# A change to a kernel

A Trainium2 kernel in Tile for eight cores. Each change is traced through the code before it is run; then its result is given, and at the end why.

## The inputs

From the reference program:

~~~python
kernel_name = 'mk_xattn_ffn_d1_seqx_r2_866993'
~~~

The reference program's inputs, by name, type and shape, before any split over the cores:

~~~text
x: bfloat16 [8, 512, 512]
ctx_1024: bfloat16 [8, 77, 512]
L0_xattn_Wq: bfloat16 [512, 512]
L0_xattn_bq: bfloat16 [512]
L0_xattn_Wk: bfloat16 [512, 512]
L0_xattn_bk: bfloat16 [512]
L0_xattn_Wv: bfloat16 [512, 512]
L0_xattn_bv: bfloat16 [512]
L0_ffn_W_qkv: bfloat16 [512, 1536]
L0_ffn_b_qkv: bfloat16 [1536]
L0_ffn_W_gate: bfloat16 [512, 8]
L0_ffn_b_gate: bfloat16 [8]
L0_ffn_W_experts: bfloat16 [8, 512, 512]
L0_ffn_b_experts: bfloat16 [8, 512]
~~~

## The kernel

This version passes the check below. Parts that the changes do not touch are left out, as marked.

~~~python
import concourse.bass as bass
from concourse import mybir
from concourse.libnrt import (
    PhysicalAddress,
    get_dma_mask_from_physical,
    logical_to_physical_core_id,
)
from concourse.masks import make_identity
BF = mybir.dt.bfloat16
F32 = mybir.dt.float32
ACT = mybir.ActivationFunctionType
OP = mybir.AluOpType
AX = mybir.AxisListType
ENG = mybir.EngineType
GROUP = [list(range(8))]
CORES = ("core_a", "core_b", "hbm")
# ... lines 17 to 23 stand in the diff
    mx = wk.tile([128, 1], F32, name="fmx", bufs=1)
    pr = wk.tile([128, S], BF, name="fpr", bufs=1)
    pT = wk.tile([128, 4, 128], BF, name="fpT", bufs=1)
    ri = wk.tile([128, 1], F32, name="fri", bufs=1)
    with tc.For_i(0, 4, 1) as qt, tc.For_i(0, 4, 1) as g:
        for j in range(4):
            sc = psum.tile([128, S], F32, name="fsc", tag="sc")
            tp = psum.tile([128, 4, 128], BF, name="ftp", tag="po0")
            po = psum.tile([128, 33], F32, name="fpo", tag="po1")
            nc.vector.tensor_scalar(qm[:], q2T[:, bass.ds(g, 1), bass.ds(qt * 128, 128)].squeeze(1), blk[:, j : j + 1], None, OP.mult)
            nc.tensor.matmul(sc[:], qm[:], k2T[:, bass.ds(g, 1), :].squeeze(1), start=True, stop=True)
            nc.vector.tensor_reduce(mx[:], sc[:], axis=AX.X, op=OP.max)
            nc.vector.tensor_scalar(mx[:], mx[:], -scale, None, OP.mult)
            nc.scalar.activation(pr[:], sc[:], ACT.Exp, bias=mx[:], scale=scale)
            for kt in range(4):
                nc.tensor.transpose(tp[:, kt, :], pr[:, kt * 128 : (kt + 1) * 128], ident[:])
            nc.vector.tensor_copy(pT[:], tp[:])
            for kt in range(4):
                nc.tensor.matmul(
                    po[:], pT[:, kt, :], vaug[:, kt, bass.ds(g * 4 + j, 1), :].squeeze(1), start=(kt == 0), stop=(kt == 3)
                )
            nc.vector.reciprocal(ri[:], po[:, 32:33])
            nc.vector.tensor_scalar(
                att[:, bass.ds(qt, 1), bass.ds(g * 128 + j * 32, 32)].squeeze(1), po[:, 0:32], ri[:], None, OP.mult
            )
def kernel(tc, ins, outs):
    nc = tc.nc
    out = outs[0]
    x_d = ins["x"][0]
    ext_d = ins["ctx_1024"][0]
    def wt(ap):
        return ap.rearrange("(t p) f -> p t f", p=128)
    with (
        tc.sbuf_pool(name="const", bufs=1) as cst,
        tc.sbuf_pool(name="wts", bufs=1) as wp,
        tc.sbuf_pool(name="act", bufs=1) as ap_,
        tc.sbuf_pool(name="work", bufs=2) as wk,
        tc.sbuf_pool(name="es", bufs=3) as esp,
# ... lines 62 to 71 stand in the diff
        wg = wp.tile([128, 4, NE], BF, name="wg")
        we = wp.tile([128, NE, 4, D], BF, name="we")
        rows = wp.tile([12, 128], BF, name="rows")
        bvb = cst.tile([128, D], BF, name="bvb")
        bv2b = cst.tile([128, D], BF, name="bv2b")
        bgb = cst.tile([128, NE], BF, name="bgb")
# ... lines 78 to 89 stand in the diff
        wqkv_d = wt(ins["L0_ffn_W_qkv"][:, :])
        for j in (2, 1, 0):
            nc.sync.dma_start(out=wqkv[:, :, j * D : (j + 1) * D], in_=wqkv_d[:, :, j * D : (j + 1) * D])
        nc.sync.dma_start(out=bv2b[:], in_=ins["L0_ffn_b_qkv"][2 * D : 3 * D].partition_broadcast(128))
        nc.sync.dma_start(out=bex[:], in_=ins["L0_ffn_b_experts"][:, :])
        for e in range(NE):
            nc.sync.dma_start(out=we[:, e], in_=wt(ins["L0_ffn_W_experts"][e]))
        zt = cst.tile([128, S], BF, name="zt")
        nc.vector.memset(zt[:], 0.0)
        negh = cst.tile([128, 4], F32, name="negh")
        nc.vector.memset(negh[:], -0.5)
        iota8 = cst.tile([128, NE], F32, name="iota8")
        nc.gpsimd.iota(iota8[:], pattern=[[1, NE]], base=0, channel_multiplier=0, allow_small_or_imprecise_dtypes=True)
        blk = cst.tile([128, 4], F32, name="blk")
        nc.gpsimd.memset(blk[:], 1.0)
        nc.gpsimd.affine_select(
            out=blk[:], in_=blk[:], pattern=[[-32, 4]], base=0, channel_multiplier=1, compare_op=OP.is_ge, fill=0.0
        )
        nc.gpsimd.affine_select(
            out=blk[:], in_=blk[:], pattern=[[32, 4]], base=31, channel_multiplier=-1, compare_op=OP.is_ge, fill=0.0
# ... lines 110 to 115 stand in the diff
        xb = ap_.tile([128, 4, D], BF, name="xb", tag="xb")
        x1 = ap_.tile([128, 4, D], BF, name="x1")
        h = ap_.tile([128, 4, D], BF, name="h", tag="h")
        hT = ap_.tile([128, 4, S], BF, name="hT")
        h2 = ap_.tile([128, 4, D], BF, name="h2")
        h2T = ap_.tile([128, 4, S], BF, name="h2T")
        x1b = ap_.tile([128, 4, D], BF, name="x1b", tag="xb")
# ... lines 123 to 129 stand in the diff
        with tc.manual_schedule(engines={ENG.PE, ENG.Activation, ENG.DVE, ENG.Pool}):
            with tc.psum_pool(name="psA", bufs=1) as psA:
                def tpt():
# ... lines 133 to 152 stand in the diff
                def rstd(q):
                    nc.gpsimd.tensor_tensor(rs[:, q], sd[:, q], negh[:, q], OP.pow)
                def norm(t):
                    nc.vector.tensor_scalar(
# ... lines 157 to 162 stand in the diff
                    tp = tpt()
                    for c in range(4):
                        nc.tensor.transpose(tp[:, c, :], src[:, t, c * 128 : (c + 1) * 128], ident[:])
                    if dve:
# ... lines 167 to 287 stand in the diff
                for t in range(4):
                    nc.gpsimd.tensor_tensor(xb[:, t, :], x[:, t, :], bvb[:], OP.add)
                def x1_mm(t):
                    px = mmt()
                    nc.tensor.matmul(px[:], dg[:, t, :], vtok[:, t, :], start=True, stop=False)
                    nc.tensor.matmul(px[:], eT[:, t, :], vext[:], start=False, stop=True)
                    return px
                def x1_ev(t, px):
                    nc.vector.scalar_tensor_tensor(
                        x1[:, t, :], px[:], rr[:, t : t + 1], xb[:, t, :], OP.mult, OP.add,
                        accum_out=xs[:, t : t + 1],
                    )
                def x1_stat(t):
                    nc.vector.tensor_scalar(xs[:, t : t + 1], xs[:, t : t + 1], -1.0 / D, None, OP.mult)
                    jk = wk.tile([128, D], BF, name="jk")
                    nc.scalar.activation(
                        jk[:], x1[:, t, :], ACT.Square, bias=xs[:, t : t + 1], accum_out=sq[:, t : t + 1]
                    )
                def x1_var(t):
                    nc.vector.tensor_scalar(sd[:, t : t + 1], sq[:, t : t + 1], 1.0 / D, EPS, OP.mult, OP.add)
                def x1_norm(t):
                    nc.vector.tensor_scalar(
                        h2[:, t, :], x1[:, t, :], xs[:, t : t + 1], rs[:, t : t + 1], OP.add, OP.mult
                    )
                def x1_bn(t):
                    nc.vector.bn_stats(st[:, t, :], x1[:, t, :])
                def x1_bn_norm(t):
                    nc.vector.tensor_scalar(
                        h2[:, t, :], x1[:, t, :], mv[:, t, 0:1], rs[:, t : t + 1], OP.subtract, OP.mult
                    )
                def gate_mm(i):
                    pg = psA.tile([128, 2, NE], F32, name="pg", tag="ss", bufs=2)
# ... lines 320 to 326 left out
                def gate_ev(i, pg):
                    nc.vector.tensor_tensor(
                        lg[:, 2 * i : 2 * i + 2, :], pg[:], bgb[:].unsqueeze(1).to_broadcast([128, 2, NE]), OP.add
                    )
                def v_ops(pool, t, eng):
                    cell = {}
                    def mm(a):
                        if a == 0:
                            cell["pv"] = pool.tile(
                                [128, D], F32, name="pv2", tag="mm" if pool is psA else "pm", bufs=4 if pool is psA else 2
                            )
                        nc.tensor.matmul(
                            cell["pv"][:], h2T[:, a, t * 128 : (t + 1) * 128], wqkv[:, a, 2 * D :],
                            start=(a == 0), stop=(a == 3),
                        )
                        if a == 3:
                            src = cell["pv"][:].rearrange("p (h d) -> p h d", d=32)
                            if eng is nc.scalar:
                                eng.copy(vaug[:, t, :, 0:32], src)
                            else:
                                eng.tensor_copy(vaug[:, t, :, 0:32], src)
                    return [(lambda a=a: mm(a)) for a in range(4)]
                mq = wk.tile([128, 2, 4], F32, name="mq", bufs=1)
                def qk_ops(pool, c, j, lo=0, hi=S):
                    cell = {}
                    def mm(a):
                        if a == 0:
                            cell["pq"] = pool.tile(
                                [128, S], F32, name="pq2", tag="mm" if pool is psA else "pm", bufs=4 if pool is psA else 2
                            )
                        pq = cell["pq"]
                        nc.tensor.matmul(
                            pq[:, lo:hi], wqkv[:, a, j * D + c * 128 : j * D + (c + 1) * 128], h2T[:, a, lo:hi],
                            start=(a == 0), stop=(a == 3),
                        )
                        if a == 3 and pool is not psA:
                            qk_ev(c, j, pq, lo, hi)
                    return cell, [(lambda a=a: mm(a)) for a in range(4)]
                def qk_ev_act(c, j, pq, lo, hi):
                    nc.scalar.activation(
                        (q2T, k2T)[j][:, c, lo:hi], pq[:, lo:hi], ACT.Identity, bias=bT[:, 4 + 4 * j + c : 5 + 4 * j + c]
                    )
                def qk_ev(c, j, pq, lo, hi):
                    nc.vector.tensor_scalar(
                        (q2T, k2T)[j][:, c, lo:hi], pq[:, lo:hi], bT[:, 4 + 4 * j + c : 5 + 4 * j + c], None, OP.add
                    )
                def qk_abs(c, j):
                    nc.vector.tensor_reduce(
                        mq[:, j, c : c + 1], (q2T, k2T)[j][:, c, :], axis=AX.X, op=OP.max, apply_absolute_value=True
                    )
                pe_ = mmt()
# ... lines 378 to 436 stand in the diff
                    cell, fs = qk_ops(psA, 0, j, 256, 512)
                    for f in fs:
                        f()
                    qk_ev(0, j, cell["pq"], 256, 512)
                gate_ev(0, pg0)
                gate_ev(1, pg1)
                for t in range(4):
                    nc.gpsimd.tensor_tensor(x1b[:, t, :], x1[:, t, :], bv2b[:], OP.add)
            m8 = wk.tile([128, 4, NE], F32, name="m8", bufs=1)
            i8 = wk.tile([128, 4, NE], mybir.dt.uint32, name="i8", bufs=1)
            i8f = wk.tile([128, 4, 2], F32, name="i8f", bufs=1)
            ge = wk.tile([128, 4, NE], F32, name="ge", bufs=1)
            gs = wk.tile([128, 4], F32, name="gs", bufs=1)
            k0 = wk.tile([128, 4, NE], F32, name="k0", bufs=1)
            k1 = wk.tile([128, 4, NE], F32, name="k1", bufs=1)
            comb = wk.tile([128, 4, NE], BF, name="comb", bufs=1)
            for t in range(4):
                nc.vector.max(m8[:, t, :], lg[:, t, :])
            nc.vector.tensor_tensor(ge[:], lg[:], m8[:, :, 0:1].to_broadcast([128, 4, NE]), OP.subtract)
# ... lines 456 to 458 left out
            iob = iota8[:].unsqueeze(1).to_broadcast([128, 4, NE])
            nc.vector.tensor_tensor(k0[:], iob, i8f[:, :, 0:1].to_broadcast([128, 4, NE]), OP.is_equal)
            nc.vector.tensor_tensor(k1[:], iob, i8f[:, :, 1:2].to_broadcast([128, 4, NE]), OP.is_equal)
            nc.vector.tensor_tensor(k0[:], k0[:], k1[:], OP.add)
            def gate_exp():
                nc.scalar.activation(ge[:], ge[:], ACT.Exp)
            def gate_comb():
                nc.vector.tensor_reduce(gs[:], ge[:], axis=AX.X, op=OP.add)
                nc.vector.reciprocal(gs[:], gs[:])
                nc.vector.tensor_tensor(k0[:], k0[:], ge[:], OP.mult)
                nc.vector.tensor_tensor(comb[:], k0[:], gs[:].unsqueeze(2).to_broadcast([128, 4, NE]), OP.mult)
            def gate_rest(pool):
                tp = pool.tile([128, 4, 128], BF, name="ctp", tag="pm", bufs=2)
                for t in range(4):
                    nc.tensor.transpose(tp[:NE, t, :], comb[:, t, :], ident[:])
                nc.vector.tensor_copy(cT[:], tp[:NE])
                cdram = nc.dram_tensor("cdram", [NE, S], BF)
                nc.sync.dma_start(out=cdram[:, :], in_=cT[:].rearrange("e t s -> e (t s)"))
                nc.sync.dma_start(
                    out=cb[:],
                    in_=cdram[:, :].rearrange("e s -> (e s)").partition_broadcast(128).rearrange("p (e s) -> p e s", e=NE),
                )
            def hs_ev(e):
                nc.vector.tensor_tensor(hs[:, e], h2T[:], cb[:, e, :].unsqueeze(1).to_broadcast([128, 4, S]), OP.mult)
            recv = [ap_.tile([128, 8, D], BF, name=f"recv{t}") for t in range(4)]
            stage = [ap_.tile([128, D], BF, name=f"stage{t}") for t in range(4)]
            scale = 1.0 / (32.0**0.5)
            with tc.psum_pool(name="psB", bufs=1, reuse_waits="tile") as psB:
                state = {"pm": {}}
                def moe_pm(t):
                    if t not in state["pm"]:
                        state["pm"][t] = psB.tile([128, D], F32, name="pm", tag="pm", bufs=2)
                    return state["pm"][t]
                def moe_ops(t, lo=0, hi=D):
                    def bias():
                        nc.tensor.matmul(moe_pm(t)[:, lo:hi], cT[:, t, :], bex[:, lo:hi], start=True, stop=False)
                    def mm(e, a):
                        nc.tensor.matmul(
                            moe_pm(t)[:, lo:hi], hs[:, e, a, t * 128 : (t + 1) * 128], we[:, e, a, lo:hi],
                            start=False, stop=(e == NE - 1 and a == 3),
                        )
                    return [bias] + [(lambda e=e, a=a: mm(e, a)) for e in range(NE) for a in range(4)]
# ... lines 501 to 509 stand in the diff
                        f()
                    done[0] = min(len(fill), done[0] + n)
                def guard(pb_ap):
                    mp = wk.tile([128, 4], F32, name="mp", bufs=1)
                    mp4 = wk.tile([128, 4, 4], F32, name="mp4", bufs=1)
                    nc.vector.tensor_tensor(mp[:], mq[:, 0, :], mq[:, 1, :], OP.mult)
                    nc.vector.tensor_tensor(
                        mp4[:], mp[:].unsqueeze(2).to_broadcast([128, 4, 4]),
                        blk[:].unsqueeze(1).to_broadcast([128, 4, 4]), OP.mult,
                    )
                    pb = pb_ap
                    nc.tensor.matmul(
                        pb, ones[:], mp4[:].rearrange("p a b -> p (a b)"), start=False, stop=True, skip_group_check=True
                    )
                    fl = wk.tile([1, 1], F32, name="fl", bufs=1)
                    nc.vector.tensor_reduce(fl[:], pb, axis=AX.X, op=OP.max)
                    nc.vector.tensor_scalar(flag[:], fl[:], BOUND / scale, None, OP.is_le)
# ... lines 527 to 535 stand in the diff
                            nc.tensor.matmul(
                                po[qt // 2][:, qt % 2, j, :], es[:, j, qt * 128 : (qt + 1) * 128],
                                vaug[:, kt, 4 * g + j, :],
                                start=(kt == 0 and j == 0 and qt % 2 == 0), stop=(kt == 3), skip_group_check=True,
                            )
                def po_ev(g, po):
                    for i in range(2):
                        ri = wk.tile([128, 2, 4], F32, name="ri")
                        nc.vector.reciprocal(ri[:], po[i][:, :, :, 32])
                        nc.vector.tensor_tensor(
                            att[:, 2 * i : 2 * i + 2, g * 128 : (g + 1) * 128].rearrange("p u (j d) -> p u j d", d=32),
                            po[i][:, :, :, 0:32], ri[:].unsqueeze(3).to_broadcast([128, 2, 4, 32]), OP.mult,
                        )
                for r, (g, kt) in enumerate(units):
                    sc = psB.tile([128, 4, S], F32, name="sc", tag="sc")
                    es = esp.tile([128, 4, S], BF, name="es")
# ... lines 552 to 556 left out
                    for u in range(2):
                        nc.scalar.activation(
                            es[:, 2 * u : 2 * u + 2, :], sc[:, 2 * u : 2 * u + 2, :], ACT.Exp, scale=scale
                        )
                    if r == 0:
                        gate_exp()
                    if pend:
                        av(*pend, 2, 4)
                        if pend[1] == 3:
                            po_ev(pend[0], pend[3])
# ... lines 567 to 579 stand in the diff
                    if r == 14:
                        guard(pot[1][0:1, 264:280])
                    av(g, kt, es, po, 0, 2)
                    pend = (g, kt, es, po)
                av(*pend, 2, 4)
# ... lines 585 to 591 stand in the diff
                            dst = logical_to_physical_core_id(arm.logical - me, arm.node_id_4, trn_type="TRN2")
                            if me:
                                pa = PhysicalAddress.from_phys(dst, node_id=arm.node_id_4)
                                cc.remote_dma(
                                    recv[t][:, me, lo:hi], stage[t][:, lo:hi], remote_sem=cc.sems[i], pid=pa.pnc,
                                    routing_id=pa.rid, dma_engine_mask=get_dma_mask_from_physical(arm.pa.phys, dst),
                                )
                            else:
                                cc.wait_entry_barrier(synchronizes=[recv[t][:, :, lo:hi]])
# ... lines 601 to 606 left out
                                nc.sync.dma_start(out=rows_t[:, 0, :], in_=stage[t][:, lo:hi])
                                cc.wait_inc(cc.sems[i], n, acquire=[recv[t][:, :, lo:hi]])
                                nc.sync.dma_start(out=rows_t[:, 1:, :], in_=recv[t][:, 1:, lo:hi])
                    safe = nc.values_load(
                        flag[:], min_val=0, max_val=1,
                        skip_runtime_bounds_check_because="the flag is the result of a comparison",
# ... lines 613 to 627 stand in the diff
                                state["pm"].pop(3, None)
                                for f in moe_ops(3, lo, hi):
                                    f()
                                send(3 + k, 3, lo, hi)
~~~

## The check

Each version is built for the chip and then run in the instruction-level simulator with its race detector on. The run must end, and the outputs must be finite and agree with the reference within bounds. A version can fail by a data race, a semaphore race, a deadlock, NaN or inf, wrong values, a read of memory that it has not written, or a refusal by the build. The simulator fills memory that was never written with NaN and refuses most reads of bytes that still belong to an earlier tile. Tile gives a tile its slot at its first write; tiles of one tag take their slots in the order in which the code first writes them, while other ready work may be reordered; a deadlock over slots is found when the kernel is built.

## Change 1, to the kernel above

~~~diff
--- before.py
+++ after.py
@@ -17,7 +17,7 @@
 D, S, E, H, NE = 512, 512, 77, 16, 8
 EPS = 1e-5
 def input_shard_spec():
-    return {"x": (CORES, None, None), "ctx_1024": (CORES, None, None)}
+    return {"x": (CORES, None, None), "ctx_1024": (CORES, None, None), "L0_xattn_Wk": (CORES, None)}
 BOUND = 60.0
 def fallback(tc, nc, psum, wk, att, q2T, k2T, vaug, blk, ident, scale):
     qm = wk.tile([128, 128], BF, name="fqm", bufs=1)
@@ -62,10 +62,8 @@
     ):
         x = ap_.tile([128, 4, D], BF, name="x")
         xr = wt(x_d)
-        for t in range(4):
-            (nc.scalar if t == 1 else nc.sync).dma_start(out=x[:, t, :], in_=xr[:, t, :])
         wq = wp.tile([128, 4, D], BF, name="wq")
-        wkk = wp.tile([128, 4, D], BF, name="wkk")
+        wks = wp.tile([64, D], BF, name="wks")
         ext = wp.tile([E, D], BF, name="ext")
         wv = wp.tile([128, 4, D], BF, name="wv")
         wqkv = wp.tile([128, 4, 3 * D], BF, name="wqkv")
@@ -78,12 +76,16 @@
         bex = cst.tile([NE, D], BF, name="bex")
         ident = cst.tile([128, 128], BF, name="ident")
         make_identity(nc, ident[:])
-        nc.sync.dma_start(out=wq[:], in_=wt(ins["L0_xattn_Wq"][:, :]))
         nc.gpsimd.dma_start(out=rows[0:4, :], in_=ins["L0_xattn_bq"][:].rearrange("(a b) -> a b", b=128))
+        wq_d = wt(ins["L0_xattn_Wq"][:, :])
+        nc.sync.dma_start(out=wks[:], in_=ins["L0_xattn_Wk"][:, :])
+        for a in range(4):
+            (nc.scalar if a == 1 else nc.sync).dma_start(out=wq[:, a, :], in_=wq_d[:, a, :])
+        for t in range(4):
+            nc.sync.dma_start(out=x[:, t, :], in_=xr[:, t, :])
         nc.gpsimd.dma_start(out=rows[4:12, :], in_=ins["L0_ffn_b_qkv"][0 : 2 * D].rearrange("(a b) -> a b", b=128))
-        nc.sync.dma_start(out=wkk[:], in_=wt(ins["L0_xattn_Wk"][:, :]))
+        nc.sync.dma_start(out=wv[:], in_=wt(ins["L0_xattn_Wv"][:, :]))
         nc.sync.dma_start(out=ext[:], in_=ext_d)
-        nc.sync.dma_start(out=wv[:], in_=wt(ins["L0_xattn_Wv"][:, :]))
         nc.sync.dma_start(out=bvb[:], in_=ins["L0_xattn_bv"][:].partition_broadcast(128))
         nc.sync.dma_start(out=wg[:], in_=wt(ins["L0_ffn_W_gate"][:, :]))
         nc.sync.dma_start(out=bgb[:], in_=ins["L0_ffn_b_gate"][:].partition_broadcast(128))
@@ -110,6 +112,13 @@
         )
         ones = cst.tile([128, 1], F32, name="ones")
         nc.gpsimd.memset(ones[:], 1.0)
+        one1 = cst.tile([1, 1], BF, name="one1")
+        nc.gpsimd.memset(one1[:], 1.0)
+        mine = wp.tile([128, 5, 64], BF, name="mine")
+        nc.gpsimd.memset(mine[:, 4, :], 0.0)
+        every = wp.tile([128, 5, 8, 64], BF, name="every")
+        epst = cst.tile([128, 1], F32, name="epst")
+        nc.gpsimd.memset(epst[:], EPS)
         vaug = ap_.tile([128, 4, H, 33], BF, name="vaug")
         nc.gpsimd.memset(vaug[:, :, :, 32:33], 1.0)
         dmy = cst.tile([128, 1], F32, name="dmy")
@@ -123,7 +132,7 @@
         att = ap_.tile([128, 4, D], BF, name="att", tag="vtok")
         q2T = ap_.tile([128, 4, S], BF, name="q2T", tag="qT")
         k2T = ap_.tile([128, 4, S], BF, name="k2T", tag="h")
-        hs = ap_.tile([128, NE, 4, S], BF, name="hs")
+        hs = ap_.tile([128, NE, 4, S], BF, name="hs", tag="hs")
         cb = ap_.tile([128, NE, S], BF, name="cb")
         cT = wk.tile([NE, 4, 128], BF, name="cT", bufs=1)
         flag = wk.tile([1, 1], mybir.dt.int32, name="flag", bufs=1)
@@ -133,20 +142,21 @@
                     return psA.tile([128, 4, 128], BF, name="tp", tag="tp", bufs=2)
                 def mmt():
                     return psA.tile([128, S], F32, name="mm", tag="mm", bufs=4)
-                nc.scalar.activation(dmy[:], negh[:, 0:1], ACT.Exp)
-                wu = mmt()
-                for i in range(9):
-                    nc.tensor.matmul(wu[:], zt[:, :128], zt[:], start=True, stop=True)
+                nc.scalar.activation(dmy[:], epst[:], ACT.Sqrt)
                 st = wk.tile([128, 4, 6], F32, name="st", bufs=1)
                 mv = wk.tile([128, 4, 2], F32, name="mv", bufs=1)
                 sd = wk.tile([128, 4], F32, name="sd", bufs=1)
-                xm = wk.tile([128, 1], F32, name="xm", bufs=1)
                 rs = wk.tile([128, 4], F32, name="rs", bufs=1)
-                wkT = wp.tile([128, 4, D], BF, name="wkT")
                 extT = wp.tile([128, 4, E], BF, name="extT")
                 bT = cst.tile([128, 12], F32, name="bT")
+                bqT = cst.tile([128, 4], BF, name="bqT")
                 def bn(t):
                     nc.vector.bn_stats(st[:, t, :], x[:, t, :])
+                def agg1(t):
+                    nc.vector.bn_aggr(mv[:, t, :], st[:, t, :])
+                    nc.scalar.activation(sd[:, t : t + 1], mv[:, t, 1:2], ACT.Sqrt, bias=epst[:])
+                def rec(t):
+                    nc.vector.reciprocal(rs[:, t : t + 1], sd[:, t : t + 1])
                 def agg(t):
                     nc.vector.bn_aggr(mv[:, t, :], st[:, t, :])
                     nc.vector.tensor_scalar(sd[:, t : t + 1], mv[:, t, 1:2], EPS, None, OP.add)
@@ -157,6 +167,7 @@
                         h[:, t, :], x[:, t, :], mv[:, t, 0:1], rs[:, t : t + 1], OP.subtract, OP.mult
                     )
                 def warm(n):
+                    wu = mmt()
                     for _ in range(n):
                         nc.tensor.matmul(wu[:], zt[:, :128], zt[:], start=True, stop=True)
                 def transp(src, dstT, t, dve=False):
@@ -167,121 +178,130 @@
                         nc.vector.tensor_copy(dstT[:, :, t * 128 : (t + 1) * 128], tp[:])
                     else:
                         nc.scalar.copy(dstT[:, :, t * 128 : (t + 1) * 128], tp[:])
-                def wk_tr(hh):
+                warm(8)
+                wqT = ap_.tile([128, 4, D], BF, name="wqT", tag="vtok")
+                wkT = wp.tile([128, 4, 64], BF, name="wkT")
+                tp = tpt()
+                for hh in range(4):
+                    nc.tensor.transpose(tp[:, hh, :64], wks[:, hh * 128 : (hh + 1) * 128], ident[:64, :64])
+                nc.vector.tensor_copy(wkT[:], tp[:, :, :64])
+                for a in range(4):
+                    tp = tpt()
+                    for hh in range(4):
+                        nc.tensor.transpose(tp[:, hh, :], wq[:, a, hh * 128 : (hh + 1) * 128], ident[:])
+                    if a % 2 == 0:
+                        nc.vector.tensor_copy(wqT[:, :, a * 128 : (a + 1) * 128], tp[:])
+                    else:
+                        nc.scalar.copy(wqT[:, :, a * 128 : (a + 1) * 128], tp[:])
+                tpb = psA.tile([128, 12], BF, name="tpb", tag="ss", bufs=2)
+                nc.tensor.transpose(tpb[:, 0:4], rows[0:4, :], ident[:4, :4])
+                nc.vector.tensor_copy(bqT[:], tpb[:, 0:4])
+                pb_ = psA.tile([1, 64], F32, name="pb_", tag="ss", bufs=2)
+                for hh in range(4):
+                    nc.tensor.matmul(pb_[:], bqT[:, hh : hh + 1], wkT[:, hh, :], start=(hh == 0), stop=(hh == 3))
+                nc.vector.tensor_copy(mine[0:1, 4, :], pb_[:])
+                pm_ = psA.tile([128, 4, 64], F32, name="pm_", tag="mm", bufs=4)
+                for a in range(4):
+                    for hh in range(4):
+                        nc.tensor.matmul(
+                            pm_[:, a, :], wqT[:, hh, a * 128 : (a + 1) * 128], wkT[:, hh, :],
+                            start=(hh == 0), stop=(hh == 3),
+                        )
+                nc.scalar.copy(mine[:, 0:4, :], pm_[:])
+                vext = wk.tile([E, D], BF, name="vext", bufs=1)
+                vtok = ap_.tile([128, 4, D], BF, name="vtok", tag="vtok")
+                def v_tok(t, dve=False):
+                    pv = mmt()
+                    for a in range(4):
+                        nc.tensor.matmul(
+                            pv[:], hT[:, a, t * 128 : (t + 1) * 128], wv[:, a, :], start=(a == 0), stop=(a == 3)
+                        )
+                    (nc.vector.tensor_copy if dve else nc.scalar.copy)(vtok[:, t, :], pv[:])
+                with tc.collective(replica_groups=GROUP, shared_outs=[every[:]], sems=1) as cc0:
+                    cc0.remote_dma_broadcast_einops(every[:], mine[:], remote_sem=cc0.sems[0], repeat="R p a j -> S p a R j")
+                    bn(0)
+                    bn(1)
+                    agg1(0)
+                    agg1(1)
+                    bn(2)
+                    rec(0)
+                    norm(0)
+                    agg1(2)
+                    transp(h, hT, 0)
+                    bn(3)
+                    rec(1)
+                    norm(1)
+                    agg1(3)
+                    transp(h, hT, 1)
+                    rec(2)
+                    norm(2)
+                    nc.scalar.activation(dmy[:], sd[:, 3:4], ACT.Exp, scale=0.0)
+                    v_tok(0)
+                    transp(h, hT, 2, dve=True)
+                    rec(3)
+                    norm(3)
+                    transp(h, hT, 3, dve=True)
+                    v_tok(1)
                     tp = tpt()
                     for a in range(4):
-                        nc.tensor.transpose(tp[:, a, :], wkk[:, a, hh * 128 : (hh + 1) * 128], ident[:])
-                    nc.scalar.copy(wkT[:, hh, :], tp[:].rearrange("p a b -> p (a b)"))
-                bn(0)
-                jk = wk.tile([128, D], BF, name="jk")
-                nc.scalar.activation(jk[:], x[:, 1, :], ACT.Copy, accum_out=xm[:])
-                nc.scalar.activation(mv[:, 1, 0:1], xm[:], ACT.Copy, scale=1.0 / D)
-                nc.scalar.activation(xm[:], xm[:], ACT.Copy, scale=-1.0 / D)
-                jk = wk.tile([128, D], BF, name="jk")
-                nc.scalar.activation(jk[:], x[:, 1, :], ACT.Square, bias=xm[:], accum_out=mv[:, 1, 1:2])
-                nc.scalar.activation(sd[:, 1:2], mv[:, 1, 1:2], ACT.Copy, scale=1.0 / D, bias=EPS)
-                bn(2)
-                agg(0)
-                rstd(slice(0, 1))
-                bn(3)
-                agg(2)
-                rstd(slice(2, 3))
-                norm(0)
-                transp(h, hT, 0)
-                rstd(slice(1, 2))
-                agg(3)
-                rstd(slice(3, 4))
-                norm(2)
-                warm(1)
-                transp(h, hT, 2)
-                norm(1)
-                transp(h, hT, 1)
-                norm(3)
-                warm(1)
-                tpb = psA.tile([128, 12], BF, name="tpb", tag="ss", bufs=2)
-                nc.tensor.transpose(tpb[:], rows[:], ident[:12, :12])
-                transp(h, hT, 3, dve=True)
-                nc.vector.tensor_copy(bT[:], tpb[:])
-                kx = wk.tile([128, 4, E], BF, name="kx", bufs=1)
-                qT = ap_.tile([128, 4, S], BF, name="qT", tag="qT")
+                        nc.tensor.transpose(tp[:, a, :E], ext[:, a * 128 : (a + 1) * 128], ident[:E, :E])
+                    nc.vector.tensor_copy(extT[:], tp[:, :, :E])
+                    tpb2 = psA.tile([128, 12], BF, name="tpb2", tag="ss", bufs=2)
+                    nc.tensor.transpose(tpb2[:], rows[:], ident[:12, :12])
+                    nc.vector.tensor_copy(bT[:], tpb2[:])
+                    cc0.wait_inc(cc0.sems[0], 16, acquire=[every[:]])
+                pbt = psA.tile([128, 4], F32, name="pbt", tag="ss", bufs=2)
                 for c in range(4):
-                    pq = mmt()
+                    nc.tensor.matmul(
+                        pbt[:, c : c + 1], every[0:1, 4, 2 * c : 2 * c + 2, :].rearrange("p r j -> p (r j)"), one1[:], start=True, stop=True
+                    )
+                bpT = wk.tile([128, 4], F32, name="bpT", bufs=1)
+                nc.vector.tensor_copy(bpT[:], pbt[:])
+                pT = ap_.tile([128, 4, S], BF, name="pT", tag="qT")
+                prod = ap_.tile([128, 4, S], F32, name="prod", tag="hs")
+                for c in range(4):
+                    pp = mmt()
                     for a in range(4):
                         nc.tensor.matmul(
-                            pq[:], wq[:, a, c * 128 : (c + 1) * 128], hT[:, a, :], start=(a == 0), stop=(a == 3)
-                        )
-                    nc.vector.tensor_scalar(qT[:, c, :], pq[:], bT[:, c : c + 1], None, OP.add)
-                    wk_tr(c)
-                    if c == 2:
-                        tp = tpt()
-                        for a in range(4):
-                            nc.tensor.transpose(tp[:, a, :E], ext[:, a * 128 : (a + 1) * 128], ident[:E, :E])
-                        nc.scalar.copy(extT[:], tp[:, :, :E])
-                pk = psA.tile([128, 4, E], F32, name="pk", tag="mm", bufs=4)
-                for hh in range(4):
-                    for a in range(4):
-                        nc.tensor.matmul(
-                            pk[:, hh, :], wkk[:, a, hh * 128 : (hh + 1) * 128], extT[:, a, :],
+                            pp[:], every[:, a, 2 * c : 2 * c + 2, :].rearrange("p r j -> p (r j)"), hT[:, a, :],
                             start=(a == 0), stop=(a == 3),
                         )
-                nc.scalar.copy(kx[:], pk[:])
-                vext = wk.tile([E, D], BF, name="vext", bufs=1)
-                vtok = ap_.tile([128, 4, D], BF, name="vtok", tag="vtok")
-                sself = wk.tile([128, 4], F32, name="sself", bufs=1)
-                mx = wk.tile([128, 4], F32, name="mx", bufs=1)
+                    nc.scalar.activation(pT[:, c, :], pp[:], ACT.Identity, bias=bpT[:, c : c + 1])
+                    nc.vector.scalar_tensor_tensor(
+                        prod[:, c, :], pp[:], bpT[:, c : c + 1], hT[:, c, :], OP.add, OP.mult
+                    )
+                pe_ = mmt()
+                for a in range(4):
+                    nc.tensor.matmul(pe_[:E, :], extT[:, a, :], wv[:, a, :], start=(a == 0), stop=(a == 3))
+                nc.scalar.copy(vext[:], pe_[:E, :])
+                ps_s = psA.tile([128, 4, E + 1], F32, name="ps_s", tag="ss", bufs=2)
+                for t in range(4):
+                    q = slice(t * 128, (t + 1) * 128)
+                    for c in range(4):
+                        nc.tensor.matmul(ps_s[:, t, :E], pT[:, c, q], extT[:, c, :], start=(c == 0), stop=(c == 3))
+                    for c in range(4):
+                        nc.tensor.matmul(ps_s[:, t, E : E + 1], prod[:, c, q], ones[:], start=(c == 0), stop=(c == 3))
                 nm = wk.tile([128, 4], F32, name="nm", bufs=1)
-                e0 = wk.tile([128, 4], F32, name="e0", bufs=1)
-                ee = wk.tile([128, 4, E], BF, name="ee", bufs=1)
+                ee = wk.tile([128, 4, E + 1], BF, name="ee", bufs=1)
                 ssum = wk.tile([128, 4], F32, name="ssum", bufs=1)
                 rr = wk.tile([128, 4], F32, name="rr", bufs=1)
                 dg = wk.tile([128, 4, 128], BF, name="dg", bufs=1)
                 eT = wk.tile([E, 4, 128], BF, name="eT", bufs=1)
-                ps_s = [None, None]
-                def scores(i):
-                    ps_s[i] = psA.tile([128, 2, E], F32, name="ps_s", tag="ss", bufs=2)
-                    pps = []
-                    for t in (2 * i, 2 * i + 1):
-                        pp = mmt()
-                        pps.append(pp)
-                        for hh in range(4):
-                            lw = qT[:, hh, t * 128 : (t + 1) * 128]
-                            nc.tensor.matmul(ps_s[i][:, t % 2, :], lw, kx[:, hh, :], start=(hh == 0), stop=(hh == 3))
-                            nc.tensor.matmul(pp[:], lw, wkT[:, hh, :], start=(hh == 0), stop=(hh == 3))
-                    return pps
-                def self_score(t, pp):
-                    jk = wk.tile([128, D], BF, name="jk")
-                    nc.vector.tensor_tensor_reduce(
-                        out=jk[:], in0=pp[:], in1=h[:, t, :], op0=OP.mult, op1=OP.add, scale=1.0, scalar=0.0,
-                        accum_out=sself[:, t : t + 1],
-                    )
-                def softmax(i):
-                    q = slice(2 * i, 2 * i + 2)
-                    nc.vector.tensor_reduce(mx[:, q], ps_s[i][:], axis=AX.X, op=OP.max)
-                    nc.vector.tensor_tensor(mx[:, q], mx[:, q], sself[:, q], OP.max)
-                    nc.vector.tensor_tensor(e0[:, q], sself[:, q], mx[:, q], OP.subtract)
-                    nc.vector.tensor_scalar(nm[:, q], mx[:, q], -1.0, None, OP.mult)
-                    nc.scalar.activation(e0[:, q], e0[:, q], ACT.Exp)
-                    for t in (2 * i, 2 * i + 1):
-                        nc.scalar.activation(
-                            ee[:, t, :], ps_s[i][:, t % 2, :], ACT.Exp, bias=nm[:, t : t + 1],
-                            accum_out=ssum[:, t : t + 1],
-                        )
-                    for t in (2 * i, 2 * i + 1):
-                        nc.vector.tensor_scalar(dg[:, t, :], ident[:], e0[:, t : t + 1], None, OP.mult)
-                    nc.vector.tensor_tensor(ssum[:, q], ssum[:, q], e0[:, q], OP.add)
-                    nc.vector.reciprocal(rr[:, q], ssum[:, q])
+                nc.vector.tensor_reduce(nm[:], ps_s[:], axis=AX.X, op=OP.max, negate=True)
+                for t in range(4):
+                    nc.scalar.activation(
+                        ee[:, t, :], ps_s[:, t, :], ACT.Exp, bias=nm[:, t : t + 1], accum_out=ssum[:, t : t + 1]
+                    )
+                v_tok(2)
+                v_tok(3, dve=True)
                 def e_tr(i):
                     tp = tpt()
                     for t in (2 * i, 2 * i + 1):
-                        nc.tensor.transpose(tp[:E, t % 2, :], ee[:, t, :], ident[:])
+                        nc.tensor.transpose(tp[:E, t % 2, :], ee[:, t, :E], ident[:])
+                    for t in (2 * i, 2 * i + 1):
+                        nc.vector.tensor_scalar(dg[:, t, :], ident[:], ee[:, t, E : E + 1], None, OP.mult)
                     nc.vector.tensor_copy(eT[:, 2 * i : 2 * i + 2, :], tp[:E, 0:2, :])
-                def v_tok(t):
-                    pv = mmt()
-                    for a in range(4):
-                        nc.tensor.matmul(
-                            pv[:], hT[:, a, t * 128 : (t + 1) * 128], wv[:, a, :], start=(a == 0), stop=(a == 3)
-                        )
-                    nc.scalar.copy(vtok[:, t, :], pv[:])
+                    nc.vector.reciprocal(rr[:, 2 * i : 2 * i + 2], ssum[:, 2 * i : 2 * i + 2])
                 xs = wk.tile([128, 4], F32, name="xs", bufs=1)
                 sq = wk.tile([128, 4], F32, name="sq", bufs=1)
                 lg = wk.tile([128, 4, NE], F32, name="lg", bufs=1)
@@ -378,59 +398,44 @@
                 for a in range(4):
                     nc.tensor.matmul(pe_[:E, :], extT[:, a, :], wv[:, a, :], start=(a == 0), stop=(a == 3))
                 nc.scalar.copy(vext[:], pe_[:E, :])
-                pp = scores(0)
-                self_score(0, pp[0])
-                self_score(1, pp[1])
-                softmax(0)
-                v_tok(0)
-                v_tok(1)
                 e_tr(0)
                 px = [x1_mm(0), x1_mm(1)]
                 x1_ev(0, px[0])
                 x1_stat(0)
+                e_tr(1)
+                px += [x1_mm(2), x1_mm(3)]
                 x1_ev(1, px[1])
                 x1_bn(1)
+                x1_ev(2, px[2])
+                x1_stat(2)
                 x1_var(0)
                 agg(1)
                 rstd(slice(0, 2))
-                pp = scores(1)
-                self_score(2, pp[0])
-                v_tok(2)
-                self_score(3, pp[1])
+                x1_ev(3, px[3])
+                x1_stat(3)
                 x1_norm(0)
                 x1_bn_norm(1)
-                v_tok(3)
-                softmax(1)
+                warm(4)
                 transp(h2, h2T, 0)
                 transp(h2, h2T, 1)
-                e_tr(1)
-                px = [x1_mm(2), x1_mm(3)]
+                x1_var(2)
+                x1_var(3)
+                rstd(slice(2, 4))
+                x1_norm(2)
+                x1_norm(3)
                 pg0 = gate_mm(0)
-                for f in v_ops(psA, 0, nc.scalar):
-                    f()
-                x1_ev(2, px[0])
-                x1_stat(2)
-                x1_ev(3, px[1])
-                x1_bn(3)
-                x1_var(2)
-                agg(3)
-                rstd(slice(2, 4))
-                for f in v_ops(psA, 1, nc.scalar):
-                    f()
-                x1_norm(2)
-                x1_bn_norm(3)
+                for t in range(2):
+                    for f in v_ops(psA, t, nc.scalar):
+                        f()
                 halves = []
-                for c in range(2):
-                    for j in (1, 0):
-                        cell, fs = qk_ops(psA, c, j, 0, 256)
-                        for f in fs:
-                            f()
-                        halves.append((c, j, cell))
-                for c, j, cell in halves[:2]:
-                    qk_ev_act(c, j, cell["pq"], 0, 256)
+                for j in (1, 0):
+                    cell, fs = qk_ops(psA, 0, j, 0, 256)
+                    for f in fs:
+                        f()
+                    halves.append((0, j, cell))
                 transp(h2, h2T, 2)
                 transp(h2, h2T, 3, dve=True)
-                for c, j, cell in halves[2:]:
+                for c, j, cell in halves:
                     qk_ev_act(c, j, cell["pq"], 0, 256)
                 pg1 = gate_mm(1)
                 for j in (0, 1):
@@ -501,9 +506,12 @@
                 fill = v_ops(psB, 2, nc.vector) + v_ops(psB, 3, nc.vector)
                 for c in range(1, 4):
                     for j in (1, 0):
-                        fill += qk_ops(psB, c, j, 256 if c == 1 else 0, S)[1]
-                m0 = moe_ops(0)
-                fill += m0 + moe_ops(1)
+                        fill += qk_ops(psB, c, j)[1]
+                def moe_ev(t):
+                    nc.vector.tensor_tensor(stage[t][:], moe_pm(t)[:], x1b[:, t, :], OP.add)
+                for t in range(2):
+                    fill += moe_ops(t) + [lambda t=t: moe_ev(t)]
+                fill += moe_ops(2)
                 done = [0]
                 def filler(n):
                     for f in fill[done[0] : done[0] + n]:
@@ -527,9 +535,9 @@
                 po = None
                 units = [(g, kt) for g in range(4) for kt in range(4)]
                 pend = None
-                HS = {5: (0,), 6: (1, 2), 7: (3,), 8: (4,), 9: (5, 6), 10: (7,)}
+                HS = {4: (0,), 5: (1,), 6: (2, 3), 7: (4,), 8: (5, 6), 9: (7,)}
                 ABS = {10: 0, 11: 1, 12: 2, 13: 3}
-                FILL = [5, 5, 6, 6] + [5] * 7 + [6] * 5
+                FILL = [5, 5, 5, 6, 6, 5] + [6] * 10
                 def av(g, kt, es, po, j0, j1):
                     for j in range(j0, j1):
                         for qt in range(4):
@@ -567,13 +575,13 @@
                     if kt == 0:
                         pot = [psB.tile([128, 280], F32, name=f"po{i}", tag=f"po{i}") for i in range(2)]
                         po = [p[:, :264].rearrange("p (u j d) -> p u j d", u=2, j=4) for p in pot]
+                    if r == 2:
+                        gate_rest(psB)
                     for e in HS.get(r, ()):
                         hs_ev(e)
                     filler(FILL[r])
                     if r == 0:
                         gate_comb()
-                    if r == 1:
-                        gate_rest(psB)
                     if r in ABS:
                         qk_abs(ABS[r], 0)
                         qk_abs(ABS[r], 1)
@@ -585,7 +593,10 @@
                 po_ev(pend[0], pend[3])
                 with tc.collective(replica_groups=GROUP, shared_outs=[r[:] for r in recv], sems=5) as cc:
                     def send(i, t, lo, hi):
-                        nc.vector.tensor_tensor(stage[t][:, lo:hi], moe_pm(t)[:, lo:hi], x1b[:, t, lo:hi], OP.add)
+                        if t < 2:
+                            nc.vector.tensor_tensor(stage[t][:], stage[t][:], att[:, t, :], OP.add)
+                        else:
+                            nc.vector.tensor_tensor(stage[t][:, lo:hi], moe_pm(t)[:, lo:hi], x1b[:, t, lo:hi], OP.add)
                         rows_t = out[:, t * 128 : (t + 1) * 128, lo:hi].rearrange("r p d -> p r d")
                         for arm in tc.SwitchCoreId([ENG.Pool, ENG.SP], n=256):
                             me = arm.logical % 8
@@ -613,15 +624,13 @@
                     )
                     with tc.If(safe < 1):
                         fallback(tc, nc, psB, wk, att, q2T, k2T, vaug, blk, ident, scale)
-                    for t in range(4):
+                    for t in (2, 3):
                         nc.gpsimd.tensor_tensor(x1b[:, t, :], att[:, t, :], x1b[:, t, :], OP.add)
-                    filler(len(fill))
                     for t in range(4):
                         if t < 2:
                             send(t, t, 0, D)
                         elif t == 2:
-                            for f in moe_ops(2):
-                                f()
+                            filler(len(fill))
                             send(2, 2, 0, D)
                         else:
                             for k, (lo, hi) in enumerate(((0, D // 2), (D // 2, D))):
~~~

### Trace

1. The hunks, in order.
 - Shard spec: `L0_xattn_Wk` is split on dim 0 over eight cores, 64 rows each.
 - Loads: `wkk` becomes `wks [64, D]`; `wq` and `x` load in four pieces each; the order on the queues moves.
 - Constants: `one1`, `mine [128,5,64]`, `every [128,5,8,64]`, `epst`. `hs` gets tag "hs".
 - Front: Sqrt statistics (`agg1`, `rec`), `wqT` on tag "vtok", `pm_` on "mm", `tpb`/`pb_`/`tpb2`/`pbt`/`ps_s` on "ss", collective `cc0` with one semaphore, `pT` on "qT", `prod` F32 on "hs".
 - Softmax over E+1 columns, with the self score as column 77.
 - x1 and gate section: reordered; `qk_ops` in psA for c=0 only.
 - Fill list: full width for c=1..3, `moe_ev`, and `moe_ops(2)`; HS and FILL constants; `gate_rest` at r=2.
 - Tail: `send` for t<2 adds `att` into `stage[t]`; the x1b add covers t=2,3; `filler(len(fill))` moves to t==2.

2. Does the new algebra match the old? Old scores were (h Wq + bq)·(Wk part). `wkT[p,hh,j]` = Wk[row j, hh*128+p], from transposes of [64,128] into [128,64] with `ident[:64, :64]`. `wqT[p,hh,i]` = Wq[i, hh*128+p]. So `pm_[i,a,j]` is row a*128+i of Wq·Wkᵀ for this core's 64 columns, and `pb_` is bq·Wkᵀ for the same columns. `every[:, a, 2*c : 2*c+2, :]` flattens to 128 columns, block c, provided core R fills index R. `pp` is then that product applied to hT, and `bpT` its bias. Ext scores use `pT` with `extT`; the self score is the column sum of `prod` = (pp+bp)*hT through `ones`. Each operand is SBUF for PE, with PSUM output. The formula closes.

3. PSUM in psA: "tp" 2 + "mm" 4 + "ss" 2 = 8 banks. `ps_s` is 4*78*4 = 1248 bytes, one bank. Do its several `start=True` groups disturb each other? The Trainium skill's PSUM page states that `first_mm` clears bits over the bank and not data. Here each group runs its four matmuls to the end before the next starts, so no open partial sum loses its bits. The same holds for `pm_` and `pbt`. Closed. An odd 77-element transpose into `tp[:, a, :E]` zeroes only slot 77 of the same row of 128, which nobody reads.

4. Slots. Tag "vtok": `wqT` is last read by the `pm_` matmuls, then `vtok` is written at `v_tok(0)`, then `att` in `po_ev`. Tag "qT": `pT` is last read by the `ps_s` matmuls, `q2T` first written in `qk_ev_act`. Tag "hs": `prod` (8 KiB) is last read before `ps_s` is complete, `hs` (32 KiB) first written at r=4. Tag "h": `h` is last read by its transposes, before `k2T`. "ss" runs tpb, pb_, tpb2, pbt, ps_s, pg0, pg1; each predecessor's reader is issued before its reuse. In "mm", px0..px3 hold four slots; the only one taken from near by is `pe_`'s, whose `nc.scalar.copy(vext[:], ...)` is earlier in the code. `warm(4)` follows all four `x1_ev` calls. No circular wait shows.

5. `cc0`: `remote_dma_broadcast_einops(...)` and `wait_inc(cc0.sems[0], 16, acquire=[every[:]])`. Whether eight arrivals total 16 depends on the builder; the Trainium skill does not say how this broadcast shares the sixteen engines. Two engines for each of eight sources would give it. `mine` is fully written before: memset of row 4, the DVE write of `mine[0:1, 4, :]`, and the copy of rows 0..3. This remains an unproven point, not a finding.

6. Statistics: `agg1` gives sqrt(var+eps) and `rec` its reciprocal, so `rs` is right. `agg(1)` afterwards uses `st` from `x1_bn(1)`. For t=2,3, `x1_stat` and `x1_var` feed `rstd(slice(2, 4))`. The bf16 pointer scalar `ee[:, t, E : E + 1]` is legal: the Trainium skill's scalar-operand page says the Vector engine reads a [P,1] scalar at its own dtype. `vext` is now written twice with the same values, in order.

7. The fill list by hand. `v_ops` give 4+4 = 8, indices 0..7. `qk_ops` for c=1,2,3 and two j give 24, indices 8..31. `moe_ops(t)` is 1 + 8*4 = 33, plus one `moe_ev`. So t=0 takes 32..65 (`moe_ev(0)` at 65) and t=1 takes 66..99 (`moe_ev(1)` at 99). `moe_ops(2)` takes 100..132. Length 133.

8. FILL: 5+5+5+6+6+5 = 32, and ten sixes are 60, total 92 over r=0..15. Producers against consumers: at r=6 indices 32..37 run moe bias, e=0 and the first of e=1; `hs_ev` 0 and 1 ran at r=4,5. At r=8, indices 44..49 touch e=2,3,4, all done. At r=10, index 61 is e=7, done at r=9. `k2T` c=1 (8..15) finishes by r=2, before g=1 at r=4. `gate_rest` at r=2 takes a "pm" slot with one open qk tile (done=10), and two slots suffice.

9. Is `moe_ev(1)` issued within the loop? After r=15, `done[0]` = 92. Index 99 is not reached: entries 92..98 (seven matmuls of t=1) and `moe_ev(1)` remain. The old tail had `filler(len(fill))` before the send loop; the diff deletes it there and keeps a call only under `elif t == 2`. Old FILL summed 87 of 98 entries, so the old code depended on that flush.

10. Follow the tail. t=0: `send(0, 0, 0, D)` reads `stage[0]`, written at index 65 (r=11, entries 62..67). Fine. t=1: `send(1, 1, 0, D)` runs
 `nc.vector.tensor_tensor(stage[t][:], stage[t][:], att[:, t, :], OP.add)`
 with `stage[1]`. The only earlier writer would be `moe_ev(1)`, still in the list. The flush comes one trip later. Could another line write it? `stage` is only allocated by `ap_.tile` and written by `moe_ev` and `send`. The left-out lines 552-556 stand where the score matmuls into `sc` must be; no printed line there advances `done`. The `If` body calls `fallback`, which gets no `stage`.

11. Consequence: at t=1 the add takes bytes of `stage[1]` that nothing wrote, and it is the tile's first write, reading itself. Those bytes are sent to the core `dst` and to `out`. The later `moe_ev(1)` at t==2 overwrites `stage[1]` after the send, so the rows never get repaired. This does not depend on scheduling, because a read placed before its writer in the code is not moved behind it by dependency tracking.

12. Remaining places: `x1b` for t=0,1 no longer gets `att`, matching the add in `send`; for t=2,3 the gpsimd add precedes their sends. `moe_ops(3)` gets a "pm" slot after `moe_ev(1)`. No further fault.

13. Weighing: the `cc0` count is uncertain but unproven; the read of unwritten `stage[1]` is certain on every schedule, as 92 < 100. NaN would be its result, but the read itself comes first. The forecast is a read of memory never written.

Verdict before the run: it reads memory that it has not written, or goes out of bounds (chance of passing: 4 in 100).

### Result

The version read memory that it had not written, or went out of bounds.

~~~text
concourse.bass_interp.WorkerFailure: Worker process crashed during simulation: 1 (exit code 1), 2 (exit code 1), 3 (exit code 1), 4 (exit code 1), 5 (exit code 1), 6 (exit code 1), 7 (exit code 1), 8 (exit code 1)
Worker 1 raised RuntimeError: Attempt to read data for sbuf tensor stage1_626 (id: 85) accessed memory that's uninitialized
(The other workers' errors are in this exception's `raised`, and on stderr.)
~~~

## Trying a fix

Steps 9 to 11 found this fault: `stage1_626` in the message is `stage[1]`, read by `send(1, 1, 0, D)` before `moe_ev(1)`. A repair must run entries 92 to 99 before the send loop, leaving the 33 of `moe_ops(2)` for t == 2.

~~~diff
--- before.py
+++ after.py
@@ -627,4 +627,5 @@
                     for t in (2, 3):
                         nc.gpsimd.tensor_tensor(x1b[:, t, :], att[:, t, :], x1b[:, t, :], OP.add)
+                    filler(len(fill) - 33 - done[0])
                     for t in range(4):
                         if t < 2:
~~~

The list has 133 entries, so the new call runs 133 - 33 - 92 = 8 of them and ends with `moe_ev(1)`, which writes all of `stage[1]` before its send. The later flush runs only `moe_ops(2)`, whose "pm" slot `moe_ev(0)` has freed. No tile is added. A race or a wrong value behind the first fault is the remaining risk; all eight workers had already passed the front and the unit loop. Chance of passing: 87 in 100.

The patched version passed the check.

The run confirms that the eight entries ahead of the send loop cure the fault; the patched version was not run on a chip. `send(0, 0, 0, D)` now stands behind `moe_ev(1)` on the Vector queue, an order it does not need; the call could stand between the first two sends, so "must run entries 92 to 99 before the send loop" is too strict: they must be issued before `send(1, 1, 0, D)`. "all eight workers had already passed the front and the unit loop" goes too far: only worker 1's error is printed.

## Why change 1 failed

The deciding rule is the check's: it refuses most reads of bytes that nothing has written, this Vector add's read of `stage[1]` among them. Before the change, `filler(len(fill))` ahead of the send loop drained whatever `FILL` had left. On a chip (not run), `stage[1]` would hold stale bytes plus `att`, without the expert sum and `x1b`, and would be sent before `moe_ev(1)` overwrites it.

The trace in hindsight. The forecast was right, and by the real cause. Steps 7 to 9 decided it: the sum of 92, index 99 for `moe_ev(1)` and the length of 133 hold, as do the old sums of 87 and 98. Step 2 holds. Two details are false and harmless. Step 8 gives `k2T` c=1 the indices 8..15 and ends them by r=2: its entries are 8 to 11, which do end at r=2, while 12 to 15 belong to `q2T`, and index 15 runs at r=3, still before unit (1, 0) at r=4. Step 4 says that the only "mm" slot taken from near by is that of `pe_`: `pe_` is made twice, and `v_tok(2)` and `v_tok(3)` take "mm" slots near by too, all of them copied out earlier in the code. Step 5 left the count of 16 open; the broadcast with `repeat=` is a push in which each of the eight senders adds 2 to every receiver's semaphore, which gives 16, and the patched version passes with that line kept. Step 10 rested on left-out lines 552-556, and the message agrees with its reading.

To carry over. When a change moves the flush of a hand-paced work list, add up the paced counts and compare them with the index of each entry that a later consumer needs before it is issued.
